# A change to a kernel

A Trainium2 kernel in Tile. Each change is traced through the code before it is run; then its result is given, and at the end why.

## The inputs

From the reference program:

~~~python
kernel_name = 'mk_seq_postln_d1_jaxref_r8_c759ae'
_drawn_inputs = setup_inputs
def setup_inputs(seed: int=0):
    np.random.seed(seed)
    _w = jnp.asarray
    def _L0_attn_setup():
        import jax, jax.numpy as jnp
        import numpy as np
        D_MODEL = 128
        N_HEADS = 16
        WINDOW = 32
        SEQ = 512
        BATCH = 1
        NEG_INF = -1e+30
        key = jax.random.key(seed)
        ks = jax.random.split(key, 5)
        scale = 0.02
        inp = {'x': jax.random.normal(ks[0], (BATCH, SEQ, D_MODEL), jnp.float32)}
        for i, name in enumerate(['Wq', 'Wk', 'Wv', 'Wo']):
            inp[name] = jax.random.normal(ks[1 + i], (D_MODEL, D_MODEL), jnp.float32) * scale
        for name in ['bq', 'bk', 'bv', 'bo']:
            inp[name] = jnp.zeros((D_MODEL,), jnp.float32)
        return inp
    _L0_attn_in = _L0_attn_setup()
    def _L0_ffn_setup():
        import jax, jax.numpy as jnp
        import numpy as np
        B, S, D, E, F, TOP_K = (4, 256, 128, 8, 512, 2)
        key = jax.random.key(seed)
        k0, k1, k2, k3 = jax.random.split(key, 4)
        init = lambda k, shape, fan: (jax.random.normal(k, shape, jnp.float32) / np.sqrt(fan)).astype(jnp.float32)
        return {'x': jax.random.normal(k0, (B, S, D), jnp.float32), 'gate_w': init(k1, (D, E), D), 'w1': init(k2, (E, D, F), D), 'b1': jnp.zeros((E, F), jnp.float32), 'w2': init(k3, (E, F, D), F), 'b2': jnp.zeros((E, D), jnp.float32)}
    _L0_ffn_in = _L0_ffn_setup()
    _d = {'L0_attn_x': _L0_attn_in['x'], 'L0_attn_Wq': _L0_attn_in['Wq'], 'L0_attn_bq': _L0_attn_in['bq'], 'L0_attn_Wk': _L0_attn_in['Wk'], 'L0_attn_bk': _L0_attn_in['bk'], 'L0_attn_Wv': _L0_attn_in['Wv'], 'L0_attn_bv': _L0_attn_in['bv'], 'L0_attn_Wo': _L0_attn_in['Wo'], 'L0_attn_bo': _L0_attn_in['bo'], 'L0_ffn_gate_w': _L0_ffn_in['gate_w'], 'L0_ffn_w1': _L0_ffn_in['w1'], 'L0_ffn_b1': _L0_ffn_in['b1'], 'L0_ffn_w2': _L0_ffn_in['w2'], 'L0_ffn_b2': _L0_ffn_in['b2']}
    _x0 = _d['L0_attn_x']
    _d['L0_attn_x'] = jax.random.normal(jax.random.fold_in(jax.random.key(seed), 1), (32, 256, 128), dtype=_x0.dtype)
    del _x0
    return _d
def setup_inputs(seed=0):
    import zlib
    import numpy as np
    out = dict(_drawn_inputs(seed))
    spreads = {'L0_attn_bq': (0.0, 0.8),
     'L0_attn_bk': (0.0, 0.8),
     'L0_attn_bv': (0.0, 0.1),
     'L0_attn_bo': (0.0, 0.1),
     'L0_ffn_b1': (0.0, 0.1),
     'L0_ffn_b2': (0.0, 0.1)}
    factors = {'L0_attn_Wq': 7.801, 'L0_attn_Wk': 7.443}
    for name, (base, spread) in spreads.items():
        noise = np.random.default_rng([zlib.crc32(name.encode()), seed]).standard_normal(out[name].shape)
        drawn = base * np.exp(spread * noise) if base else spread * noise
        out[name] = jnp.asarray(drawn.astype(out[name].dtype))
    for name, factor in factors.items():
        out[name] = (out[name] * factor).astype(out[name].dtype)
    return out
~~~

## The kernel

This version passes the check below. Parts that the changes do not touch are left out, as marked.

~~~python
# ... lines 1 to 3 stand in the diff
import concourse.tile as tile
from concourse import mybir
from concourse.bass import ts
from concourse.masks import make_identity
from concourse._compat import with_exitstack
F32 = mybir.dt.float32
# ... lines 10 to 15 stand in the diff
AX = mybir.AxisListType
PSUM = bass.MemoryType.PSUM
P = 128
TB = 512
NT = TB // P
W = 32
NEG = -1.0e30
# ... lines 23 to 83 stand in the diff
    tc: tile.TileContext,
    x: bass.AP,
    Wq: bass.AP,
    bq: bass.AP,
    Wk: bass.AP,
    bk: bass.AP,
    Wv: bass.AP,
    bv: bass.AP,
    Wo: bass.AP,
    bo: bass.AP,
# ... lines 94 to 99 left out
):
    nc = tc.nc
    B, S, D = x.shape
    E, _, F = w1.shape
    H = 16
    HD = D // H
    HG = P // W
    NG = H // HG
    NB = S // W
    NBLK = B * S // TB
    FC = F // P
    DE = D + E
    WC = F + FC * D + FC + D
    SCALE = 1.0 / math.sqrt(HD)
    xf = x.rearrange("b s d -> (b s) d").rearrange("(n j p) d -> n p j d", j=NT, p=P)
    of = out.rearrange("b s d -> (b s) d").rearrange("(n j p) d -> n p j d", j=NT, p=P)
    const = ctx.enter_context(tc.tile_pool(name="const", bufs=1))
    io = ctx.enter_context(tc.tile_pool(name="io", bufs=3))
    p1 = ctx.enter_context(tc.tile_pool(name="p1", bufs=1))
    p2 = ctx.enter_context(tc.tile_pool(name="p2", bufs=2))
    p3 = ctx.enter_context(tc.tile_pool(name="p3", bufs=3))
    small = ctx.enter_context(tc.tile_pool(name="small", bufs=3))
    keep = ctx.enter_context(tc.tile_pool(name="keep", bufs=1))
    wpool = ctx.enter_context(tc.tile_pool(name="wpool", bufs=6))
    dram = ctx.enter_context(tc.tile_pool(name="dram", bufs=1, space=bass.MemoryType.DRAM))
# ... lines 125 to 128 left out
    segs = []
    for n in SEGMENTS:
        R = n * TB // P + 2
        nt = E * R + E
# ... lines 133 to 138 left out
    seg_of = [g for g in segs for _ in range(g["n"])]
    assert len(seg_of) == NBLK
    xt = {}
    def load_x(i):
        xt[i] = io.tile([P, NT, D], F32, tag="x", name=f"x_{i}")
        nc.sync.dma_start(xt[i], xf[i])
    load_x(0)
    NR = E * FC + 4
    rows = const.tile([NR, P], F32, name="rows")
    nc.scalar.dma_start(rows[0 : E * FC, :], b1.rearrange("e (c f) -> (e c) f", f=P))
    for n, src in enumerate((bq, bk, bv, bo)):
# ... lines 150 to 156 left out
    for t, src in ((wq_sb, Wq), (wk_sb, Wk), (wv_sb, Wv), (wog[:, 0:D], Wo), (gate_sb, gate_w)):
        nc.sync.dma_start(t, src)
    wcat = dram.tile([E, P, WC], F32, name="wcat")
# ... lines 160 to 179 left out
    qmask = const.tile([P, HG], F32, name="qmask")
# ... lines 181 to 191 left out
    bq_c, bk_c, bv_c, bo_c = (biases[:, E * FC + n : E * FC + n + 1] for n in range(4))
    bqm = const.tile([P, HG], F32, name="bqm")
# ... lines 194 to 278 left out
    for g in segs:
# ... lines 280 to 282 left out
        base = const.tile([P, E + 1], F32, name=f"base_{g['first']}")
# ... lines 284 to 286 left out
        done = const.tile([1, E + 1], F32, name=f"done_{g['first']}")
        nc.gpsimd.iota(done, pattern=[[g["R"] // 2, E + 1]], base=0, channel_multiplier=0,
                       allow_small_or_imprecise_dtypes=True)
        g["done"] = done
    bank = ps_y.tile([P, 2 * 2 * P], F32, name="bank")
    xT_bank = bank[:, 0 : 2 * P]
    y_bank = bank[:, 2 * P :].rearrange("p (n d) -> p n d", d=D)
    issued = {}
    def apart(engine, dma, others, reason):
        if issued.get(engine) in others:
            engine.nop()
        ins = issued[engine] = dma()
        for o in others:
            tc.declare_no_dep(ins.ins, o.ins, reason=reason)
        return ins
# ... lines 302 to 318 stand in the diff
        nc.tensor.matmul(t[:, 0, :], wq_sb, d["xT"], start=True, stop=True)
        nc.tensor.matmul(t[:, 1, :], wk_sb, d["xT"], start=True, stop=True)
        for j in range(NT):
            nc.tensor.matmul(
                t[:, 2 + j // 2, (j % 2) * DE : (j % 2 + 1) * DE], d["xT"][:, ts(j, P)], wvg,
# ... lines 324 to 346 stand in the diff
    def v_in(i, h):
        nc.sync.dma_start(
            v_bds[i % 2][h * W : (h + 1) * W, :, h * W : (h + 1) * W],
            st[i]["vd"][:, h * W : (h + 1) * W].rearrange("(n k) c -> k n c", k=W),
        )
    def x_bias(i):
        vx = st[i]["vx"]
        xb = p2.tile([P, NT, DE], F32, tag="xb", name=f"xb_{i}")
        nc.gpsimd.tensor_tensor(xb[:, :, 0:D], xt[i], bcast(brow[:, 0:D], 1, NT), ALU.add)
        nc.gpsimd.tensor_tensor(
            xb[:, :, D:DE], vx[:, :, D:DE], bcast(brow[:, D:DE], 1, NT), ALU.add
        )
        st[i]["xb"] = xb
    def scores(i, u):
# ... lines 361 to 368 left out
        for n in range(NB):
            t0 = u * S + n * W
            for g in range(NG):
                rows_g = slice(g * W, (g + 1) * W)
                if n == 0:
                    keys = bcast(d["kT"][rows_g, t0 : t0 + W], 1, 2)
                else:
                    keys = d["kT"][rows_g, t0 - W : t0 + W]
# ... lines 377 to 382 left out
    def greatest(i, u, half):
        d = st[i]
        d["mx", u, half] = small.tile([P, 2 * NB], F32, tag="mx", name=f"mx_{i}_{u}_{half}")
        src = d["s_ps", u][:, 2 * half : 2 * half + 2].rearrange("p g n k -> p (g n) k")
        nc.vector.tensor_reduce(d["mx", u, half], src, AX.X, ALU.max)
    def less_max(i, u, half):
        d = st[i]
        gs = slice(2 * half, 2 * half + 2)
        nc.vector.tensor_tensor(
            d["s", u][:, gs].rearrange("p g n k -> p (g n) k"),
            d["s_ps", u][:, gs].rearrange("p g n k -> p (g n) k"),
            bcast(d["mx", u, half], 2, 2 * W), ALU.subtract,
        )
    def exps(i, u, half):
        s = st[i]["s", u][:, 2 * half : 2 * half + 2].rearrange("p g n k -> p (g n k)")
        nc.scalar.activation(s, s, AF.Exp, scale=SCALE)
    def transposed(i, u, half):
        gs = slice(2 * half, 2 * half + 2)
        if half == 0:
            st[i]["pT", u] = p1.tile([P, NG, NB * 2 * W], F32, tag="pT", name=f"pT_{i}_{u}")
        nc.vector.transpose(
            st[i]["pT", u][:, gs].rearrange("p g k -> p (g k)"),
            st[i]["s", u][:, gs].rearrange("p g n k -> p (g n k)"),
        )
    def weighted(i, u):
        d = st[i]
        a = ps([P, 2, S], f"a_ps_{i}_{u}")
        pT = d["pT", u]
# ... lines 411 to 416 left out
                )
        for n in range(NB):
            v = v_bds[i % 2][:, u * NB + n, :].rearrange("p (c g) -> p g c", g=NG)
            for g in range(NG):
                cols = min(2 * W, S - n * W)
                nc.tensor.matmul(
                    a[g * W : (g + 1) * W, 0, n * W : n * W + cols], v[:, g],
                    pT[:, g, (2 * n + 1) * W : (2 * n + 1) * W + cols],
                    start=False, stop=(n == NB - 1), skip_group_check=True,
                )
# ... lines 427 to 433 stand in the diff
    def scaled(i, u):
        aT = p1.tile([P, S], F32, tag="aT", name=f"aT_{i}_{u}")
        nc.vector.tensor_tensor(aT, st[i]["a", u][:, 0, :], st[i]["r", u], ALU.mult)
        st[i]["aT", u] = aT
    def output(i, u):
        d = st[i]
        t = ps([P, 2, DE], f"o_ps_{i}_{u}")
        for j in range(2):
            nc.tensor.matmul(t[:, j, :], d["aT", u][:, ts(j, P)], wog, start=True, stop=True)
        d["o", u] = t
    def residual(i, u):
# ... lines 445 to 451 stand in the diff
        for j in range(n):
            nc.vector.bn_stats(bn[:, j, :], src[:, j, 0:D])
            nc.vector.bn_aggr(mv[:, j, :], bn[:, j, :])
        return mv
    def root(mv, n, name):
        rstd = small.tile([P, n], F32, tag="rstd", name=f"rstd_{name}")
        nc.gpsimd.tensor_scalar(rstd, mv[:, :, 1], EPS, None, ALU.add)
        nc.gpsimd.tensor_tensor(rstd, rstd, minus_half[:, 0:n], ALU.pow)
        return rstd
    def rooted(i, u):
        st[i]["rstd", u] = root(st[i]["mv", u], 2, f"a{i}_{u}")
    def normed(i, u):
        d = st[i]
        if u == 0:
            d["x1"] = keep.tile([P, NT, D], F32, name=f"x1_{i}")
            d["lg"] = small.tile([P, NT, E], F32, tag="lg", name=f"lg_{i}")
        js = slice(2 * u, 2 * u + 2)
        xr, mv, rstd = d["xr", u], d["mv", u], d["rstd", u]
# ... lines 470 to 480 stand in the diff
        d = st[i]
        full = [P, NT, E]
        lg = d["lg"]
        kk = tiny(i, [P, 2, NT, E], "kk")
        def first_of_greatest(vals, n):
            m = tiny(i, [P, NT], f"m{n}")
            nc.vector.tensor_reduce(m, vals, AX.X, ALU.max)
            k = kk[:, n - 1]
            nc.vector.tensor_tensor(k, vals, bcast(m, 2, E), ALU.is_equal)
# ... lines 490 to 502 left out
        d.update(kk=kk, mb=mb, gap=gap)
    def ranks(i):
        mb = st[i]["mb"]
        r_ps = ps([P, NT + 1, E], f"r_ps_{i}")
        nc.tensor.matmul(
            r_ps[:, 0:NT, :], cnt_w[:, 0, :], mb, start=True, stop=False, skip_group_check=True
        )
        for j in range(NT):
            nc.tensor.matmul(
                r_ps[:, j + 1 : NT + 1, :], cnt_w[:, 1, :], bcast(mb[:, j, :], 1, NT - j),
                start=False, stop=(j == NT - 1), skip_group_check=True,
            )
        st[i]["r_ps"] = r_ps
    def place(i):
# ... lines 517 to 525 left out
        rows = keep.tile([P, 2, NT], I32, name=f"rows_{i}")
# ... lines 527 to 529 left out
    def scatter(i, j, n):
        d, g = st[i], seg_of[i]
        ins = apart(
            nc.gpsimd,
            lambda: nc.gpsimd.indirect_dma_start(
                g["xs"], bass.IndirectOffsetOnAxis(ap=d["rows"][:, n, j : j + 1], axis=0),
                d["x1"][:, j, :], None,
            ),
            g["scatters"] + g["reads"], "rows of their own",
        )
        g["scatters"] = g["scatters"] + [ins]
        d["scattered"] = g["scatters"]
    def share(i):
# ... lines 543 to 552 stand in the diff
        d, g = st[i], seg_of[i]
        rows = P if last else 2 * P
        m = d["m"][last]
        row = [1, E + 1]
        q = tiny(i, row, "q")
        shift = (rows - 1) / (2 * rows)
        nc.vector.tensor_scalar(
            q, g["base"][0:1], 1.0 / rows, shift if last else -shift, ALU.mult, ALU.add
        )
# ... lines 562 to 565 left out
            nc.vector.scalar_tensor_tensor(a, g["done"], -2.0, q, ALU.mult, ALU.add)
        else:
            nc.vector.tensor_tensor(a, q, g["done"], ALU.subtract)
# ... lines 569 to 580 left out
        sel = tiny(i, [1, 2, RMAX], f"sel{int(last)}", I32)
# ... lines 582 to 590 left out
        if last:
            tail = tiny(i, [1, E], "tail", I32)
            nc.vector.tensor_copy(tail, g["base"][0:1, 0:E])
            for e in range(E):
                r = nc.values_load(
                    tail[0:1, e : e + 1], engines=[SP], min_val=0, max_val=(g["nt"] - 1) * P,
                    skip_runtime_bounds_check_because="counts of a segment's tokens bound it",
                )
                ins = apart(
                    nc.sync, lambda: nc.sync.dma_start(g["xs"][bass.ds(r, P), :], zero_t),
                    g["scatters"] + g["reads"], "rows after all tokens of the expert",
                )
                g["scatters"] = g["scatters"] + [ins]
            d["scattered"] = g["scatters"]
        else:
            dn = tiny(i, row, "dn")
            nc.vector.tensor_tensor(dn, a, c, ALU.subtract)
            nc.vector.tensor_scalar(dn, dn, float(m), 0.0, ALU.add, ALU.max)
            nc.vector.tensor_tensor(dn, dn, a, ALU.min)
# ... lines 610 to 651 stand in the diff
        for c in range(2):
            f = ts(2 * half + c, P)
            if p["k"] == 2:
                nc.tensor.matmul(h_ps[:, c, :], p["ws"][0][:, f], p["xT"], start=True, stop=True)
                continue
            for n in range(p["nt"]):
                nc.tensor.matmul(
                    h_ps[:, c, ts(n, P)], p["ws"][n][:, f], p["xT"][:, ts(n, P)],
                    start=True, stop=True,
                )
    def gelu(p, half):
        if half == 0:
            p["h"] = p2.tile([P, FC, 2 * P], F32, tag="h", name=f"h_{p['name']}")
        for c in range(2):
            b = F + FC * D + 2 * half + c
            if p["k"] == 2:
                parts = [(slice(0, 2 * P), p["ws"][0])]
            else:
                parts = [(slice(n * P, (n + 1) * P), p["ws"][n]) for n in range(p["nt"])]
            for cols, w in parts:
                nc.scalar.activation(
                    p["h"][:, 2 * half + c, cols], p["h_ps"][half][:, c, cols], AF.Gelu,
                    bias=w[:, b : b + 1],
                )
    def down(p):
        y_ps = y_bank
        for n in range(p["nt"]):
            for c in range(FC):
                nc.tensor.matmul(
                    y_ps[:, n, :], p["h"][:, c, ts(n, P)],
                    p["ws"][n][:, F + c * D : F + (c + 1) * D],
                    start=(c == 0), stop=(c == FC - 1),
                )
        p["y_ps"] = y_ps
# ... lines 686 to 698 left out
    def stored(p, n):
        g, k = seg_of[p["i"]], p["k"]
        dst = g["ys"].rearrange("(t k p) d -> t p k d", k=k, p=P)[bass.ds(p["ids"][n], 1)]
        ins = apart(
# ... lines 703 to 708 left out
        )
        g["writes"].append(ins)
    def gather(i, j, n):
        d, g = st[i], seg_of[i]
        if (j, n) == (0, 0):
            d["yg"] = p2.tile([P, NT, 2, D], F32, tag="yg", name=f"yg_{i}")
        ins = nc.gpsimd.indirect_dma_start(
            d["yg"][:, j, n, :].bitcast(I32), None, g["ys"],
            bass.IndirectOffsetOnAxis(ap=d["rows"][:, n, j : j + 1], axis=0),
# ... lines 718 to 772 stand in the diff
        n = i - g["first"] + 1
        m = certain(n) - certain(n - 1)
# ... lines 775 to 879 stand in the diff
    "L0_ffn_w2", "L0_ffn_b2",
]
def kernel(**inputs):
    import numpy as _np
    import concourse.bacc as _bacc
    import concourse.tile as _tile
    from concourse import mybir as _mybir
    from concourse.bass_utils import run_bass_kernel_spmd as _run
    nc = _bacc.Bacc("TRN2", target_bir_lowering=False, num_devices=1)
    arrays, args = {}, []
    for name in _INS:
# ... lines 891 to 893 left out
        args.append(nc.dram_tensor(f"in_{name}_dram", a.shape, dt, kind="ExternalInput").ap())
    shape = tuple(inputs["L0_attn_x"].shape)
    args.append(nc.dram_tensor("out_0_dram", shape, _mybir.dt.float32, kind="ExternalOutput").ap())
# ... lines 897 to 900 left out
~~~

## The check

Each version is built for the chip and then run in the instruction-level simulator with its race detector on. The run must end, and the outputs must be finite and agree with the reference within bounds. A version can fail by a data race, a semaphore race, a deadlock, NaN or inf, wrong values, a read of memory that it has not written, or a refusal by the build. The simulator fills memory that was never written with NaN and refuses most reads of bytes that still belong to an earlier tile. Tile gives a tile its slot at its first write; tiles of one tag take their slots in the order in which the code first writes them, while other ready work may be reordered; a deadlock over slots is found when the kernel is built.

## Change 1, to the kernel above

~~~diff
--- before.py
+++ after.py
@@ -1,3 +1,4 @@
+import heapq
 import math
 from contextlib import ExitStack
 import concourse.bass as bass
@@ -10,6 +11,10 @@
 BF16 = mybir.dt.bfloat16
 I32 = mybir.dt.int32
 SP = mybir.EngineType.SP
+PE = mybir.EngineType.PE
+ACT = mybir.EngineType.Activation
+DVE = mybir.EngineType.DVE
+POOL = mybir.EngineType.Pool
 AFTER = mybir.DependencyInfo(mybir.DependencyClass.Sync, mybir.DependencyReason.DATA)
 AF = mybir.ActivationFunctionType
 ALU = mybir.AluOpType
@@ -23,61 +28,86 @@
 EPS = 1e-5
 RMAX = 21
 SEGMENTS = (8, 5, 3)
-UNIT = 18.27
-WHEN = dict(
-    load_x=-73.35,
-    x_transposed=-24.07,
-    project=-8.8,
-    projected=-7.0,
-    v_out=-4.32,
-    v_in=9.25,
-    x_bias=7.59,
-    scores=-3.61,
-    greatest=(2.5, 2.58),
-    less_max=(3.7, 4.56),
-    exps=(5.77, 6.72),
-    transposed=(7.8, 11.23),
-)
-THEN = dict(
-    weighted=2.24,
-    inverse=4.49,
-    scaled=6.3,
-    output=7.0,
-    residual=8.59,
-    rooted=11.6,
-    normed=13.38,
-    choose=13.5,
-    ranks=13.85,
-    place=15.29,
-    share=15.33,
-)
-SELECT = (-0.75, 8.68)
-SCATTER = (3.79, -2.93, 3.57, 20.66, 24.44, 15.22, 18.18, 15.6)
-GATHER = (2.67, 6.1, 8.85, 3.96, 11.68, 14.76, 14.3, 14.31)
-SLOTS = (5.5, 9.5, 13.42)
-PAIR = dict(
-    fetch=-12.77,
-    rows_transposed=-0.96,
-    up=(0.0, 0.6),
-    gelu=(1.82, 3.71),
-    down=4.4,
-    finish=5.82,
-    stored=(8.2, 7.2),
-)
-READY = 6.0
-AFTER_END = 4.54
-COMBINE = dict(
-    weigh=3.64,
-    summed=3.87,
-    conclude=10.49,
-    put_out=11.38,
-)
+RMAX = 21
+UNIT = 17.0
+DUE = dict(pair=0.0, down=0.0, fetch=-5.0, gather=20.0, scatter=0.0, project=-8.0, final=20.0, select=0.0, choose=0.0, then=0.0)
+SWITCH = 2.0
+ROUND_DUE = 36.0
 ROUND = 1.5 * 2.0**23
 def bcast(ap, axis, n):
     ap = ap.unsqueeze(axis)
     shape = list(ap.shape)
     shape[axis] = n
     return ap.to_broadcast(shape)
+class Plan:
+    LATENCY = {PE: 0.3, ACT: 0.15, DVE: 0.06, POOL: 0.15, SP: 0.05}
+    def __init__(self, **units):
+        self.free = dict(units)
+        self.stages, self.by_key = [], {}
+    def add(self, key, costs, run, needs=(), due=0.0, takes=(), gives=(), table=None, wait=0.0):
+        g = dict(
+            key=key, costs=costs, run=run, needs=list(needs), due=due, takes=takes, gives=gives,
+            table=table, wait=wait, n=len(self.stages), then=[],
+        )
+        self.stages.append(g)
+        self.by_key[key] = g
+    def order(self):
+        for g in self.stages:
+            g["missing"] = len(g["needs"])
+            for k in g["needs"]:
+                self.by_key[k]["then"].append(g)
+        engines = {e: None for g in self.stages for e in g["costs"]}
+        idle, ready = dict.fromkeys(engines, True), {e: [] for e in engines}
+        coming, out, table, count = [], [], None, 0
+        def later(t, what, x):
+            nonlocal count
+            count += 1
+            heapq.heappush(coming, (t, count, what, x))
+        for g in self.stages:
+            if not g["needs"]:
+                later(0.0, "ready", g)
+        while coming:
+            now = coming[0][0]
+            while coming and coming[0][0] <= now:
+                _, _, what, x = heapq.heappop(coming)
+                if what == "idle":
+                    idle[x] = True
+                elif what == "ready":
+                    for e in x["costs"]:
+                        ready[e].append(x)
+                else:
+                    for b in x["gives"]:
+                        self.free[b] += 1
+                    for g in x["then"]:
+                        g["missing"] -= 1
+                        if not g["missing"]:
+                            later(now, "ready", g)
+            for e in engines:
+                if not idle[e]:
+                    continue
+                best = None
+                for g in ready[e]:
+                    if all(self.free[b] >= g["takes"].count(b) for b in g["takes"]):
+                        at = g["due"] + SWITCH * (e is ACT and g["table"] not in (None, table))
+                        if best is None or (at, g["n"]) < best[0]:
+                            best = (at, g["n"]), g
+                if best is None:
+                    continue
+                g = best[1]
+                for o in g["costs"]:
+                    ready[o].remove(g)
+                for b in g["takes"]:
+                    self.free[b] -= 1
+                cost = g["costs"][e]
+                if e is ACT and g["table"] not in (None, table):
+                    cost, table = cost + 1.28, g["table"]
+                out.append((now, g, e))
+                idle[e] = False
+                later(now + cost, "idle", e)
+                later(now + cost + self.LATENCY[e] + g["wait"], "end", g)
+        stuck = {g["key"]: g["takes"] for r in ready.values() for g in r}
+        assert len(out) == len(self.stages), (stuck, self.free)
+        return out
 @with_exitstack
 def attention_moe_kernel(
     ctx: ExitStack,
@@ -302,17 +332,17 @@
     def after(ins, others, reason):
         for o in others:
             tc.add_manual_dep(ins.ins, o.ins.name, AFTER, reason=reason)
-    events = []
-    def at(t, f, *args):
-        events.append((t, len(events), f, args))
+    def copy(engine, out, in_):
+        nc.scalar.copy(out, in_) if engine is ACT else nc.vector.tensor_copy(out, in_)
     st = [dict() for _ in range(NBLK)]
     def x_transposed(i):
         t = ps([P, TB], f"x_ps_{i}")
         for j in range(NT):
             nc.tensor.transpose(t[:, ts(j, P)], xt[i][:, j, :], idn)
-        xT = p1.tile([P, TB], F32, tag="xT", name=f"xT_{i}")
-        nc.scalar.copy(xT, t)
-        st[i]["xT"] = xT
+        st[i]["x_ps"] = t
+    def x_copied(i, engine):
+        st[i]["xT"] = p1.tile([P, TB], F32, tag="xT", name=f"xT_{i}")
+        copy(engine, st[i]["xT"], st[i]["x_ps"])
     def project(i):
         d = st[i]
         t = ps_s.tile([P, NG, TB], F32, tag="s", name=f"qkv_ps_{i}")
@@ -324,23 +354,30 @@
                 start=True, stop=True,
             )
         d["qkv"] = t
-    def projected(i):
-        d = st[i]
-        t = d["qkv"]
-        q_bd = p1.tile([P, TB // W, HG, W], F32, tag="q_bd", name=f"q_bd_{i}")
-        for h in range(HG):
-            nc.scalar.activation(
-                q_bd[:, :, h, :], t[:, 0, :].rearrange("p (n q) -> p n q", q=W), AF.Identity,
-                bias=bqm[:, h : h + 1], scale=qmask[:, h : h + 1],
-            )
-        kT = p1.tile([P, TB], F32, tag="kT", name=f"kT_{i}")
-        nc.vector.tensor_scalar(kT, t[:, 1, :], bk_c, None, ALU.add)
-        vx = p1.tile([P, NT, DE], F32, tag="vx", name=f"vx_{i}")
-        nc.scalar.copy(
-            vx.rearrange("p (a b) c -> p a b c", b=2),
-            t[:, 2:4, 0 : 2 * DE].rearrange("p a (b c) -> p a b c", c=DE),
-        )
-        d.update(q_bd=q_bd, kT=kT, vx=vx)
+    def q_spread(i, h, engine):
+        d = st[i]
+        if "q_bd" not in d:
+            d["q_bd"] = p1.tile([P, TB // W, HG, W], F32, tag="q_bd", name=f"q_bd_{i}")
+        out = d["q_bd"][:, :, h, :]
+        in_ = d["qkv"][:, 0, :].rearrange("p (n q) -> p n q", q=W)
+        bias, scale = bqm[:, h : h + 1], qmask[:, h : h + 1]
+        if engine is ACT:
+            nc.scalar.activation(out, in_, AF.Identity, bias=bias, scale=scale)
+        else:
+            nc.vector.tensor_scalar(out, in_, scale, bias, ALU.mult, ALU.add)
+    def k_biased(i, engine):
+        kT = st[i]["kT"] = p1.tile([P, TB], F32, tag="kT", name=f"kT_{i}")
+        in_ = st[i]["qkv"][:, 1, :]
+        if engine is ACT:
+            nc.scalar.activation(kT, in_, AF.Identity, bias=bk_c)
+        else:
+            nc.vector.tensor_scalar(kT, in_, bk_c, None, ALU.add)
+    def v_copied(i, engine):
+        vx = st[i]["vx"] = p1.tile([P, NT, DE], F32, tag="vx", name=f"vx_{i}")
+        copy(
+            engine, vx.rearrange("p (a b) c -> p a b c", b=2),
+            st[i]["qkv"][:, 2:4, 0 : 2 * DE].rearrange("p a (b c) -> p a b c", c=DE),
+        )
     def v_out(i):
         vd = st[i]["vd"] = dram.tile([TB, D], F32, name=f"vd_{i}")
         nc.sync.dma_start(vd.rearrange("(j p) c -> p j c", p=P), st[i]["vx"][:, :, 0:D])
@@ -427,7 +464,6 @@
         d["a", u] = a
     def inverse(i, u):
         r = p2.tile([P, S], F32, tag="r", name=f"r_{i}_{u}")
-        nc.scalar.preload_act_table_set("natural_log_exp_and_others")
         nc.scalar.activation(r, st[i]["a", u][:, 1, :], AF.Ln)
         nc.scalar.activation(r, r, AF.Exp, scale=-1.0)
         st[i]["r", u] = r
@@ -445,7 +481,9 @@
         d = st[i]
         xr = p2.tile([P, 2, DE], F32, tag="xr", name=f"xr_{i}_{u}")
         nc.vector.tensor_tensor(xr, d["o", u], d["xb"][:, 2 * u : 2 * u + 2], ALU.add)
-        d["xr", u], d["mv", u] = xr, moments(xr, 2, f"a{i}_{u}")
+        d["xr", u] = xr
+    def measured(i, u):
+        st[i]["mv", u] = moments(st[i]["xr", u], 2, f"a{i}_{u}")
     def moments(src, n, name):
         bn = small.tile([P, n, 6], F32, tag="bn", name=f"bn_{name}")
         mv = small.tile([P, n, 2], F32, tag="mv", name=f"mv_{name}")
@@ -470,11 +508,20 @@
         nmr = small.tile([P, 2], F32, tag="nmr", name=f"nmr_{i}_{u}")
         nc.vector.scalar_tensor_tensor(nmr, mv[:, :, 0], -1.0, rstd, ALU.mult, ALU.mult)
         nc.vector.tensor_tensor(d["lg"][:, js, :], xr[:, :, D:DE], bcast(rstd, 2, E), ALU.mult)
+        d["nmr", u] = nmr
+    def applied(i, u, engine):
+        d = st[i]
+        xr, mv, rstd, nmr = (d[k, u] for k in ("xr", "mv", "rstd", "nmr"))
         for j in range(2):
-            nc.scalar.activation(
-                d["x1"][:, 2 * u + j, :], xr[:, j, 0:D], AF.Identity,
-                bias=nmr[:, j : j + 1], scale=rstd[:, j : j + 1],
-            )
+            out, in_ = d["x1"][:, 2 * u + j, :], xr[:, j, 0:D]
+            if engine is ACT:
+                nc.scalar.activation(
+                    out, in_, AF.Identity, bias=nmr[:, j : j + 1], scale=rstd[:, j : j + 1]
+                )
+            else:
+                nc.vector.tensor_scalar(
+                    out, in_, mv[:, j, 0:1], rstd[:, j : j + 1], ALU.subtract, ALU.mult
+                )
     def tiny(i, shape, tag, dtype=F32):
         return small.tile(shape, dtype, tag=tag, name=f"{tag}_{i}")
     def choose(i):
@@ -543,10 +590,13 @@
         d = st[i]
         th = tiny(i, [P, NT], "th")
         nc.scalar.activation(th, d["gap"], AF.Tanh, scale=0.5)
+        d["th"] = th
+    def shared(i):
+        th = st[i]["th"]
         c = keep.tile([P, NT, 2], F32, name=f"c_{i}")
         nc.vector.tensor_scalar(c[:, :, 0], th, 0.5, 0.5, ALU.mult, ALU.add)
         nc.vector.tensor_scalar(c[:, :, 1], th, -0.5, 0.5, ALU.mult, ALU.add)
-        d["c"] = c
+        st[i]["c"] = c
     def certain(n):
         return max(0, (n * 2 * TB - E * (2 * P - 1) + 2 * P - 1) // (2 * P))
     def select(i, last):
@@ -610,42 +660,41 @@
             nd = const.tile(row, F32, name=f"done_{i}_next")
             nc.vector.tensor_tensor(nd, dn, g["done"], ALU.add)
             g["done"] = nd
-    def fetch(p):
+    def fetch(p, n):
         i, g, sel = p["i"], seg_of[p["i"]], st[p["i"]]["sel"][p["k"] == 1]
-        d = st[i]
-        p["ws"], p["ids"] = [], []
-        xg = p3.tile([P, 2, D], F32, tag="xg", name=f"xg_{p['name']}")
-        p["xg"] = xg
-        k = p["k"]
-        for n, r in enumerate(p["rs"]):
-            e = nc.values_load(
-                sel[0:1, 0, r : r + 1], engines=[SP], min_val=0, max_val=E - 1,
-                skip_runtime_bounds_check_because="at most seven comparisons are summed",
-            )
-            w = wpool.tile([P, WC], F32, tag="w", name=f"w_{p['name']}_{n}")
-            nc.sync.dma_start(w, wcat[bass.ds(e, 1)].rearrange("o p f -> (o p) f"))
-            p["ws"] += [w] * k
-            t = nc.values_load(
-                sel[0:1, 1, r : r + 1], engines=[SP], min_val=0, max_val=g["nt"] // k - 1,
-                skip_runtime_bounds_check_because="counts of a segment's tokens bound it",
-            )
-            p["ids"].append(t)
-            src = g["xs"].rearrange("(t k p) d -> t p k d", k=k, p=P)[bass.ds(t, 1)]
-            ins = apart(
-                nc.sync,
-                lambda: nc.sync.dma_start(
-                    xg[:, n * k : (n + 1) * k, :], src.rearrange("o p k d -> (o p) k d")
-                ),
-                [o for o in g["scatters"] if o not in d["scattered"]], "later tokens",
-            )
-            after(ins, d["scattered"], "rows of the tile")
-            g["reads"].append(ins)
+        r, k = p["rs"][n], p["k"]
+        if n == 0:
+            p["xg"] = p3.tile([P, 2, D], F32, tag="xg", name=f"xg_{p['name']}")
+        e = nc.values_load(
+            sel[0:1, 0, r : r + 1], engines=[SP], min_val=0, max_val=E - 1,
+            skip_runtime_bounds_check_because="at most seven comparisons are summed",
+        )
+        w = wpool.tile([P, WC], F32, tag="w", name=f"w_{p['name']}_{n}")
+        nc.sync.dma_start(w, wcat[bass.ds(e, 1)].rearrange("o p f -> (o p) f"))
+        p["ws"] += [w] * k
+        t = nc.values_load(
+            sel[0:1, 1, r : r + 1], engines=[SP], min_val=0, max_val=g["nt"] // k - 1,
+            skip_runtime_bounds_check_because="counts of a segment's tokens bound it",
+        )
+        p["ids"].append(t)
+        src = g["xs"].rearrange("(t k p) d -> t p k d", k=k, p=P)[bass.ds(t, 1)]
+        known = st[i]["scattered"]
+        ins = apart(
+            nc.sync,
+            lambda: nc.sync.dma_start(
+                p["xg"][:, n * k : (n + 1) * k, :], src.rearrange("o p k d -> (o p) k d")
+            ),
+            [o for o in g["scatters"] if o not in known], "later tokens",
+        )
+        after(ins, known, "rows of the tile")
+        g["reads"].append(ins)
     def rows_transposed(p):
         t = xT_bank
         for n in range(p["nt"]):
             nc.tensor.transpose(t[:, ts(n, P)], p["xg"][:, n, :], idn)
+    def rows_copied(p, engine):
         p["xT"] = p3.tile([P, 2 * P], F32, tag="xTm", name=f"xTm_{p['name']}")
-        nc.scalar.copy(p["xT"][:, 0 : p["nt"] * P], t[:, 0 : p["nt"] * P])
+        copy(engine, p["xT"][:, 0 : p["nt"] * P], xT_bank[:, 0 : p["nt"] * P])
     def up(p, half):
         h_ps = ps_h.tile([P, 2, 2 * P], F32, tag="h", name=f"h_ps_{p['name']}_{half}")
         p["h_ps"][half] = h_ps
@@ -718,55 +767,123 @@
         )
         issued[nc.gpsimd] = ins
         after(ins, g["writes"], "rows of all tiles")
-    def weigh(i):
+    def weigh(i, engine):
         d = st[i]
         flat = d["yg"].rearrange("p j n d -> p (j n) d")
-        nc.gpsimd.tensor_tensor(
-            flat, flat, bcast(d["c"].rearrange("p j n -> p (j n)"), 2, D), ALU.mult
-        )
-    def summed(i):
-        d = st[i]
-        acc = p2.tile([P, NT, D], F32, tag="acc", name=f"acc_{i}")
-        nc.vector.tensor_tensor(acc, d["yg"][:, :, 0, :], d["yg"][:, :, 1, :], ALU.add)
-        nc.vector.tensor_tensor(acc, acc, d["x1"], ALU.add)
-        d["acc"], d["mvf"] = acc, moments(acc, NT, f"f{i}")
-    def conclude(i):
-        d = st[i]
-        acc, mv = d["acc"], d["mvf"]
-        rstd = root(mv, NT, f"f{i}")
-        o = io.tile([P, NT, D], F32, tag="o", name=f"o_{i}", bufs=2)
-        for j in range(NT):
-            nc.gpsimd.tensor_scalar(
-                o[:, j, :], acc[:, j, :], mv[:, j, 0:1], rstd[:, j : j + 1],
-                ALU.subtract, ALU.mult,
+        eng = nc.gpsimd if engine is POOL else nc.vector
+        eng.tensor_tensor(flat, flat, bcast(d["c"].rearrange("p j n -> p (j n)"), 2, D), ALU.mult)
+    def summed(i, engine):
+        d = st[i]
+        acc = d["acc"] = p2.tile([P, NT, D], F32, tag="acc", name=f"acc_{i}")
+        eng = nc.gpsimd if engine is POOL else nc.vector
+        eng.tensor_tensor(acc, d["yg"][:, :, 0, :], d["yg"][:, :, 1, :], ALU.add)
+    def last_moments(i):
+        d = st[i]
+        nc.vector.tensor_tensor(d["acc"], d["acc"], d["x1"], ALU.add)
+        d["mvf"] = moments(d["acc"], NT, f"f{i}")
+    def last_root(i):
+        st[i]["rstdf"] = root(st[i]["mvf"], NT, f"f{i}")
+    def last_bias(i):
+        d = st[i]
+        nmr = d["nmrf"] = small.tile([P, NT], F32, tag="nmrf", name=f"nmrf_{i}")
+        nc.vector.scalar_tensor_tensor(
+            nmr, d["mvf"][:, :, 0], -1.0, d["rstdf"], ALU.mult, ALU.mult
+        )
+    def conclude(i, j, engine):
+        d = st[i]
+        if "out" not in d:
+            d["out"] = io.tile([P, NT, D], F32, tag="o", name=f"o_{i}", bufs=2)
+        out, in_ = d["out"][:, j, :], d["acc"][:, j, :]
+        scale = d["rstdf"][:, j : j + 1]
+        if engine is ACT:
+            nc.scalar.activation(
+                out, in_, AF.Identity, bias=d["nmrf"][:, j : j + 1], scale=scale
             )
-        d["out"] = o
+        else:
+            eng = nc.gpsimd if engine is POOL else nc.vector
+            eng.tensor_scalar(out, in_, d["mvf"][:, j, 0:1], scale, ALU.subtract, ALU.mult)
     def put_out(i):
         nc.sync.dma_start(of[i], st[i]["out"])
+    plan = Plan(
+        s=1, m=1, h=2, xT_bank=1, y_bank=1,
+        x=2, xT=1, q_bd=1, kT=1, vx=1, v_bd=2, xb=2, sc=1, pT=1, r=2, aT=1, xr=2,
+        w=6, xg=3, xTm=3, hs=2, y=2, yg=2, acc=2, o=2,
+    )
+    add = plan.add
     for i in range(NBLK):
-        t0 = 2 * UNIT * i
+        t = 2 * UNIT * i
+        g = seg_of[i]
         if i:
-            at(t0 + WHEN["load_x"], load_x, i)
-        for f in (x_transposed, project, projected, v_out, x_bias):
-            at(t0 + WHEN[f.__name__], f, i)
+            add(("load_x", i), {SP: 0.39}, lambda i=i: load_x(i), due=t - 60, takes=("x",), wait=2.5)
+        tp = t + DUE["project"]
+        add(("x_transposed", i), {PE: 0.66}, lambda i=i: x_transposed(i),
+            [("load_x", i)] if i else [], tp, ("m", "xT"))
+        add(("x_copied", i), {ACT: 0.6, DVE: 0.7}, lambda e, i=i: x_copied(i, e),
+            [("x_transposed", i)], tp, (), ("m",))
+        add(("project", i), {PE: 2.65}, lambda i=i: project(i), [("x_copied", i)], tp, ("s",), ("xT",))
+        parts = [("q", i, h) for h in range(HG)]
         for h in range(HG):
-            at(t0 + WHEN["v_in"] + 0.3 * h, v_in, i, h)
+            add(("q", i, h), {ACT: 0.77, DVE: 0.77}, lambda e, i=i, h=h: q_spread(i, h, e),
+                [("project", i)], tp, ("q_bd",) if h == 0 else (), ())
+        for h in range(1, HG):
+            plan.by_key["q", i, h]["needs"].append(("q", i, 0))
+        add(("k", i), {DVE: 0.75, ACT: 0.65}, lambda e, i=i: k_biased(i, e),
+            [("project", i)], tp, ("kT",))
+        add(("v", i), {ACT: 0.61, DVE: 0.75}, lambda e, i=i: v_copied(i, e),
+            [("project", i)], tp, ("vx",))
+        parts += [("k", i), ("v", i)]
+        add(("spread", i), {SP: 0.0}, None, parts, tp, (), ("s",))
+        add(("v_out", i), {SP: 0.38}, lambda i=i: v_out(i), [("v", i)], tp, wait=2.2)
+        for h in range(HG):
+            add(("v_in", i, h), {SP: 0.48}, lambda i=i, h=h: v_in(i, h), [("v_out", i)], tp,
+                ("v_bd",) if h == 0 else (), wait=2.2)
+            if h:
+                plan.by_key["v_in", i, h]["needs"].append(("v_in", i, 0))
+        add(("x_bias", i), {POOL: 1.5}, lambda i=i: x_bias(i), [("v", i)], tp + 4, ("xb",), ("vx", "x"))
+        plan.by_key["x_bias", i]["needs"].append(("v_out", i))
         for u in range(2):
-            t = t0 + UNIT * u
-            at(t, scores, i, u)
+            ts_ = t + UNIT * u
+            k = (i, u)
+            add(("scores", *k), {PE: 2.35}, lambda k=k: scores(*k), [("spread", i)], ts_, ("s",),
+                ("q_bd", "kT") if u else ())
             for half in range(2):
-                for f in (greatest, less_max, exps, transposed):
-                    at(t + WHEN[f.__name__][half], f, i, u, half)
-            t += UNIT
-            for f in (weighted, inverse, scaled, output, residual, rooted, normed):
-                at(t + THEN[f.__name__], f, i, u)
-        for f in (choose, ranks, place, share):
-            at(t + THEN[f.__name__], f, i)
-        t += UNIT
-        for last in (False, True):
-            at(t + SELECT[last], select, i, last)
-        for n, s in enumerate(SCATTER):
-            at(t + s, scatter, i, n // 2, n % 2)
+                kh = (i, u, half)
+                add(("greatest", *kh), {DVE: 1.23}, lambda kh=kh: greatest(*kh), [("scores", *k)], ts_)
+                add(("less_max", *kh), {DVE: 1.23}, lambda kh=kh: less_max(*kh),
+                    [("greatest", *kh)] + [("less_max", i, u, 0)] * half, ts_,
+                    () if half else ("sc",), ("s",) if half else ())
+                add(("exps", *kh), {ACT: 1.04}, lambda kh=kh: exps(*kh), [("less_max", *kh)], ts_,
+                    table="exp")
+                add(("transposed", *kh), {DVE: 1.23}, lambda kh=kh: transposed(*kh),
+                    [("exps", *kh)] + [("transposed", i, u, 0)] * half, ts_,
+                    () if half else ("pT",), ("sc",) if half else ())
+            tw = ts_ + DUE["then"]
+            add(("weighted", *k), {PE: 2.2}, lambda k=k: weighted(*k),
+                [("transposed", *k, 1)] + [("v_in", i, h) for h in range(HG)], tw, ("m", "r", "aT"),
+                ("pT", "v_bd") if u else ("pT",))
+            add(("inverse", *k), {ACT: 0.8}, lambda k=k: inverse(*k), [("weighted", *k)], tw,
+                table="exp")
+            add(("scaled", *k), {DVE: 0.42}, lambda k=k: scaled(*k), [("inverse", *k)], tw, (),
+                ("m", "r"))
+            add(("output", *k), {PE: 0.47}, lambda k=k: output(*k), [("scaled", *k)], tw, ("m",), ("aT",))
+            add(("residual", *k), {DVE: 0.41}, lambda k=k: residual(*k),
+                [("output", *k), ("x_bias", i)], tw, ("xr",), ("m", "xb") if u else ("m",))
+            add(("measured", *k), {DVE: 0.92}, lambda k=k: measured(*k), [("residual", *k)], tw)
+            add(("rooted", *k), {POOL: 0.96}, lambda k=k: rooted(*k), [("measured", *k)], tw)
+            add(("normed", *k), {DVE: 0.34}, lambda k=k: normed(*k), [("rooted", *k)], tw)
+            add(("applied", *k), {ACT: 0.6, DVE: 0.7}, lambda e, k=k: applied(*k, e),
+                [("normed", *k)], tw, (), ("xr",))
+        td = tw + DUE["choose"]
+        add(("choose", i), {DVE: 2.3}, lambda i=i: choose(i), [("normed", i, 0), ("normed", i, 1)], td)
+        add(("ranks", i), {PE: 0.2}, lambda i=i: ranks(i), [("choose", i)], td, ("m",))
+        add(("place", i), {DVE: 1.0}, lambda i=i: place(i),
+            [("ranks", i)] + [("place", i - 1)] * (i > 0), td, (), ("m",))
+        add(("share", i), {ACT: 0.2}, lambda i=i: share(i), [("choose", i)], td + 10, table="gelu")
+        add(("shared", i), {DVE: 0.32}, lambda i=i: shared(i), [("share", i)], td + 10)
+        for j in range(NT):
+            for n in range(2):
+                add(("scatter", i, j, n), {POOL: 1.26}, lambda i=i, j=j, n=n: scatter(i, j, n),
+                    [("place", i), ("applied", i, j // 2)], td + DUE["scatter"], wait=1.8)
     pairs = []
     for i in range(NBLK):
         g = seg_of[i]
@@ -775,105 +892,95 @@
         rest = 2 * TB // P * n + E - 1 - 2 * certain(n) if n == g["n"] else 0
         assert max(m, rest) <= RMAX
         st[i].update(m={False: m, True: rest}, sel={})
+        t = 2 * UNIT * i + ROUND_DUE
+        last = [("place", i)]
+        for end, count in ((False, m), (True, rest)):
+            if count:
+                add(("select", i, end), {DVE: 2.6 if end else 2.1},
+                    lambda i=i, end=end: select(i, end), last, t + DUE["select"])
+                last = [("select", i, end)]
+        if last[0][0] == "select" and i + 1 < NBLK:
+            plan.by_key["place", i + 1]["needs"].append(last[0])
         rounds = [([r], 2) for r in range(m)]
         rounds += [(list(range(r, min(r + 2, rest))), 1) for r in range(0, rest, 2)]
-        for rs, k in rounds:
-            pairs.append(dict(
-                i=i, rs=rs, k=k, nt=len(rs) * k, name=f"{i}_{k}_{rs[0]}", h_ps={},
-                ready=UNIT * (2 * i + 4) + READY,
-            ))
-    events = [e for e in events if not (e[2] is select and st[e[3][0]]["m"][e[3][1]] == 0)]
-    slots = [UNIT * n + s for n in range(2 * NBLK + 2) for s in SLOTS]
-    slots += [slots[-1] + AFTER_END * (n + 1) for n in range(len(pairs))]
+        for n, (rs, k) in enumerate(rounds):
+            p = dict(i=i, rs=rs, k=k, nt=len(rs) * k, name=f"{i}_{k}_{rs[0]}", h_ps={}, ws=[], ids=[])
+            p["due"] = t + n * 2 * UNIT / max(5, len(rounds)) if i + 1 < NBLK else t + n * 4
+            pairs.append(p)
+    before = None
     for p in pairs:
-        while slots[0] < p["ready"]:
-            slots.pop(0)
-        t = p["t"] = slots.pop(0)
-        known = UNIT * (2 * p["i"] + 3) + max(SCATTER + SELECT) + 0.1
-        at(max(t + PAIR["fetch"], known), fetch, p)
-        at(t + PAIR["rows_transposed"], rows_transposed, p)
+        i, k, nt, name = p["i"], p["k"], p["nt"], p["name"]
+        due = p["due"] + DUE["pair"]
+        prev = lambda what: [(what, before["name"])] if before else []
+        scattered = [
+            ("scatter", b, j, n) for b in range(seg_of[i]["first"], i + 1)
+            for j in range(NT) for n in range(2)
+        ]
+        full = nt / 2
+        fetched = []
+        for n in range(len(p["rs"])):
+            first = [("fetch", before["name"], len(before["rs"]) - 1)] if before and n == 0 else fetched[-1:]
+            add(("fetch", name, n), {SP: 1.35}, lambda p=p, n=n: fetch(p, n),
+                [("select", i, k == 1)] + scattered + first, due + DUE["fetch"],
+                ("w", "xg") if n == 0 else ("w",), wait=3.5)
+            fetched.append(("fetch", name, n))
+        add(("rows_transposed", name), {PE: 0.33 * full}, lambda p=p: rows_transposed(p),
+            fetched + prev("rows_transposed"), due, ("xT_bank",), ("xg",))
+        add(("rows_copied", name), {ACT: 0.37, DVE: 0.42}, lambda e, p=p: rows_copied(p, e),
+            [("rows_transposed", name)], due, ("xTm",), ("xT_bank",))
         for half in range(2):
-            at(t + PAIR["up"][half], up, p, half)
-            at(t + PAIR["gelu"][half], gelu, p, half)
-        at(t + PAIR["down"], down, p)
-        at(t + PAIR["finish"], finish_pair, p)
+            last = [("up", name, 0)] if half else [(("up", before["name"], 1))] if before else []
+            add(("up", name, half), {PE: 0.9 * full}, lambda p=p, half=half: up(p, half),
+                [("rows_copied", name)] + last, due, ("h",), ("xTm",) if half else ())
+            add(("gelu", name, half), {ACT: 0.95 if k == 2 else 1.45 * full},
+                lambda p=p, half=half: gelu(p, half),
+                [("up", name, half)] + [("gelu", name, 0)] * half, due,
+                () if half else ("hs",), ("h",), table="gelu")
+        dd = due + DUE["down"]
+        add(("down", name), {PE: 1.8 * full}, lambda p=p: down(p),
+            [("gelu", name, 0), ("gelu", name, 1)] + prev("down"), dd, ("y_bank",), ("hs",))
+        add(("finish", name), {DVE: 0.42 if k == 2 else 0.57 * full}, lambda p=p: finish_pair(p),
+            [("down", name)], dd, ("y",), ("y_bank",) + ("w",) * len(p["rs"]))
         for n in range(len(p["rs"])):
-            at(t + PAIR["stored"][n], stored, p, n)
-    t_last = 0
-    for g in segs:
-        end = max(p["t"] for p in pairs if seg_of[p["i"]] is g) + PAIR["stored"][1] + 3
-        t = max(end, t_last)
-        for i in range(g["first"], g["first"] + g["n"]):
-            if t < UNIT * (2 * NBLK + 2):
-                u = math.ceil(t / UNIT)
-                u += u % 2
-                times = [UNIT * u + s for s in GATHER]
-            else:
-                times = [t + 1.3 * n for n in range(2 * NT)]
-            for n, s in enumerate(times):
-                at(s, gather, i, n // 2, n % 2)
-            for f in (weigh, summed, conclude, put_out):
-                at(times[-1] + COMBINE[f.__name__], f, i)
-            t = times[-1] + 1.0
-        t_last = t
-    needs = {
-        project: [x_transposed], projected: [project], v_out: [projected], x_bias: [projected],
-        scores: [projected], greatest: [scores], less_max: [greatest], exps: [less_max],
-        transposed: [exps], inverse: [weighted], scaled: [inverse], output: [scaled],
-        residual: [output, x_bias], rooted: [residual], normed: [rooted], ranks: [choose],
-        place: [ranks], share: [choose],
-    }
-    done = set()
-    def all_done(f, *keys):
-        for key in keys:
-            assert (f, *key) in done, (f.__name__, key)
-    halves = [(u, half) for u in range(2) for half in range(2)]
+            add(("stored", name, n), {SP: 0.36}, lambda p=p, n=n: stored(p, n),
+                [("finish", name)], dd, (), ("y",) if n + 1 == len(p["rs"]) else (), wait=2.2)
+            if n:
+                plan.by_key["stored", name, n]["needs"].append(("stored", name, n - 1))
+        before = p
+    for i in range(NBLK):
+        g = seg_of[i]
+        wrote = [
+            ("stored", p["name"], n) for p in pairs if seg_of[p["i"]] is g for n in range(len(p["rs"]))
+        ]
+        t = 2 * UNIT * (g["first"] + g["n"] + i - g["first"]) + DUE["gather"]
+        for n in range(2 * NT):
+            add(("gather", i, n), {POOL: 1.26}, lambda i=i, n=n: gather(i, n // 2, n % 2),
+                wrote + [("gather", i, 0)] * (n > 0) + [("gather", i - 1, 7)] * (i > 0 and n == 0),
+                t, ("yg",) if n == 0 else (), wait=1.8)
+        tf = t + DUE["final"]
+        add(("weigh", i), {POOL: 1.9, DVE: 1.25}, lambda e, i=i: weigh(i, e),
+            [("gather", i, n) for n in range(2 * NT)] + [("shared", i)], tf)
+        add(("summed", i), {POOL: 1.27, DVE: 0.68}, lambda e, i=i: summed(i, e), [("weigh", i)], tf,
+            ("acc",), ("yg",))
+        add(("last_moments", i), {DVE: 2.5}, lambda i=i: last_moments(i), [("summed", i)], tf)
+        add(("last_root", i), {POOL: 1.31}, lambda i=i: last_root(i), [("last_moments", i)], tf)
+        add(("last_bias", i), {DVE: 0.16}, lambda i=i: last_bias(i), [("last_root", i)], tf)
+        for j in range(NT):
+            add(("conclude", i, j), {ACT: 0.3, DVE: 0.34, POOL: 0.79},
+                lambda e, i=i, j=j: conclude(i, j, e),
+                [("last_bias", i)] + [("conclude", i, 0)] * (j > 0), tf,
+                ("o",) if j == 0 else (), ())
+        add(("put_out", i), {SP: 0.39}, lambda i=i: put_out(i), [("conclude", i, j) for j in range(NT)],
+            tf, (), ("o", "acc"), wait=2.2)
+    table = None
     with tc.manual_schedule():
-        for _, _, f, args in sorted(events, key=lambda e: e[:2]):
-            a = args if isinstance(args[0], int) else (args[0]["name"], *args[1:])
-            for g in needs.get(f, ()):
-                all_done(g, a[: 1 if g in (x_transposed, project, projected, x_bias) else 2])                     if g not in (greatest, less_max, exps) else all_done(g, a)
-            i = a[0]
-            if f is weighted:
-                all_done(transposed, (*a, 0), (*a, 1))
-                all_done(v_in, *((i, h) for h in range(HG)))
-            elif f is v_in:
-                all_done(v_out, (i,))
-                if i >= 2:
-                    all_done(weighted, (i - 2, 1))
-            elif f is choose:
-                all_done(normed, (i, 0), (i, 1))
-            elif f is select:
-                all_done(place, (i,))
-                assert (place, i + 1) not in done
-                if a[1] and st[i]["m"][False]:
-                    all_done(select, (i, False))
-            elif f is scatter:
-                all_done(place, (i,))
-            elif f is fetch:
-                p = args[0]
-                all_done(select, (p["i"], p["k"] == 1))
-                for b in range(seg_of[p["i"]]["first"], p["i"] + 1):
-                    all_done(scatter, *((b, j, n) for j in range(NT) for n in range(2)))
-            elif f is gather:
-                for p in pairs:
-                    if seg_of[p["i"]] is seg_of[i]:
-                        all_done(stored, *((p["name"], n) for n in range(len(p["rs"]))))
-            elif f is weigh:
-                all_done(gather, *((i, j, n) for j in range(NT) for n in range(2)))
-                all_done(share, (i,))
-            elif f is summed:
-                all_done(weigh, (i,))
-            elif f is conclude:
-                all_done(summed, (i,))
-            elif f is down:
-                all_done(gelu, (i, 0), (i, 1))
-            elif f is finish_pair:
-                all_done(down, (i,))
-            elif f is gelu:
-                all_done(up, a)
-            f(*args)
-            done.add((f, *a))
+        for _, g, engine in plan.order():
+            if engine is ACT and g["table"] not in (None, table):
+                table = g["table"]
+                if table == "exp":
+                    nc.scalar.preload_act_table_set("natural_log_exp_and_others")
+            if g["run"]:
+                g["run"](engine) if len(g["costs"]) > 1 else g["run"]()
 _INS = [
     "L0_attn_x", "L0_attn_Wq", "L0_attn_bq", "L0_attn_Wk", "L0_attn_bk", "L0_attn_Wv",
     "L0_attn_bv", "L0_attn_Wo", "L0_attn_bo", "L0_ffn_gate_w", "L0_ffn_w1", "L0_ffn_b1",
~~~

### Trace

1. Hunks in order.
 - Imports and constants: `heapq`, engine names, `DUE`; the time tables go.
 - `Plan`: a list scheduler with counted resources; touches no memory.
 - `x_transposed` splits off `x_copied` (tag `xT`, the `ps` bank); `projected` becomes `q_spread`, `k_biased`, `v_copied` (`q_bd`, `kT`, `vx`).
 - `inverse` loses its preload; the emitting loop gains one.
 - `residual`/`measured`, `normed`/`applied` and `share`/`shared` are splits (`mv`, `nmr`, `x1`, `th`).
 - `fetch` works per tile (`w`, `xg`, registers on SP); `rows_copied` is split off.
 - Finals are split with an engine choice (`acc`, `mv`, `rstd`, new tag `nmrf`, `o`).
 - The schedule becomes `add(...)` stages, emitted in `plan.order()`.

2. Does `order()` emit every stage after its needs? "end" is pushed at `now + cost + LATENCY + wait`, and only that decrements `missing`. A stage enters `out` later than the end of each need, so emission is a linear extension. Needs appended afterwards (`plan.by_key["q", i, h]["needs"].append(...)`) count, since `missing` is set inside `order()`. `("place", i + 1)` exists by the pairs loop. Heap ties stop at the unique `count`. `spread` has `run=None` and is skipped by `if g["run"]`. Two-engine stages take `e` first and are called with `engine`; single ones are called bare. All keys and names resolve.

3. Can the plan stick, tripping `assert len(out) == len(self.stages)`? The tightest ring is `s=1`, `q_bd=1`: `project(i)` holds `s` until `spread(i)`, whose `q` needs `q_bd`, given only by `scores(i-1,1)`, which also takes `s`. Were `project(i)` to win `s` first, it would lock. For i=1: `scores(0,0)` due 0, `scores(0,1)` due 17, `project(1)` due 34-8=26. When `spread(0)` ends, `s` is freed and both scores become ready at the same `now`, because the inner loop drains events with time `<= now`. PE then picks 0; after `less_max(0,0,1)` frees `s`, it picks 17 before 26. For i=15 the offsets are the same, 493 against 502. The smaller due closes the ring.

4. The `m=1` ring: `weighted` takes m, r and aT at once; `scaled` gives m and r; `output` takes m and gives aT; `residual` gives m. `residual` also needs `x_bias(i)`, whose `xb` (2) is returned by `residual(i-2,1)`, an earlier due. `ranks(i)` holds m until `place(i)`, which needs `place(i-1)` and the last select of i-1, both without m once `ranks(i-1)` ran, and that has the smaller due. `x_copied` returns m unconditionally. No ring remains.

5. Do the counts match real slots? A tile first written while all slots have readers later in the order could deadlock.
 - `x=2` against `io` bufs 3: block 0 loads outside the plan and its `x_bias` still gives one, so at most three are live.
 - `vx` is given at `x_bias`, which needs `v_out`; both readers have ended.
 - `pT`, `aT`, `r`, `xb`, `xr`, `yg` and `acc` follow their pools (p1=1, p2=2). `acc` is given only at `put_out`, after its last reader.
 - `w=6`, given `len(p["rs"])` times at `finish`, after gelu and down; three `xg` with two `w` each make six, and fetches are chained.
 - `h=2` and `hs=2` return at gelu and down.
 - The allocations of the score tile `sc` and of `y` are left out; their bufs cannot be checked.

6. Tags outside the plan, in `small` with 3 bufs. `mx`: two live per score tile, closed by `s=1`. `sel0`/`sel1` live from select to the last fetch of a block; rounds per block are 0,1,4,4,..., spaced 34/5=6.8. Segment 0's end has 4 plus 11 rounds (rest 71-50=21), and the next blocks have 0 and 1, so the backlog drains within about two blocks.

7. `mv` and `rstd` are shared by attention and finals. Attention can hold up to two (`xr=2`, until `applied`), finals up to two (`acc=2`), four against three. Can the order reach four? A final holds `mv` from `last_moments` through `last_root`, `last_bias` and `conclude`. `last_moments(i+1)` has a due 34 above `last_bias(i)`, and its gathers cost 8×1.26≈10 on Pool. `last_root(i)` is due at t+20, before gather(i+1) at t+34. Conclude has three engines to choose from. Attention's second holder needs `measured(i,1)` before `applied(i,0)`, about 17 units apart with the latter first in priority. Four at once needs both coincidences. The plan has no count forbidding it, so this stays a possible deadlock, not a shown one.

8. DRAM races. `fetch` uses `known = st[i]["scattered"]` and declares the rest independent as "later tokens". Its needs list every scatter of blocks first..i, so all were issued. `known` is `g["scatters"]` at block i's last scatter; an earlier block's scatter emitted after that would be misfiled. Pool takes the smallest due, and block b's are 34 per block earlier; `place` is chained, and `applied(b,1)` lagging a whole block is not seen. Zero tails: `select(last)` before the scatters leaves them in the list for the later update; after them it resets `scattered` itself. k==1 fetches need that select. Gathers need all `stored` and carry `after(ins, g["writes"], ...)`.

9. `base`: `select(i)` must precede `place(i+1)`; `last[0]` is appended to that stage's needs, and a True select follows the False one. Block 0 has m=0 and no select, so nothing is needed.

10. Operands. `q_spread` on DVE multiplies by `scale` then adds `bias`, as ACT does; two fp32 `[P,1]` scalars, PSUM in, SBUF out. `applied` on DVE does (x-mean)*rstd, ACT does x*rstd+nmr: equal. Pool variants (`weigh`, `summed`, `conclude`) touch SBUF only, so the PSUM ban in the Trainium skill's GPSIMD reference is kept. `conclude` on ACT reads `nmrf`, written by `last_bias`, a need.

11. The shared `bank`: `rows_transposed` may now fall near `down`, and a starting write clears the bank's bits, as the Trainium skill's PSUM page states. Each `down` stage issues its four-step groups contiguously on PE, so no transpose lands between c=0 and c=3. A PE write beside an ACT or DVE read is two engines on one tile, which Tile orders.

12. Tables: a move to "exp" preloads the joint set; Identity and Copy are fillers in every set. A missed preload would cost a load, not values, since a load precedes an activation needing one. Space grows only by `nmrf`, three small tiles.

13. Weighing: no certain fault was found. The riskiest new access is the `mv` write in `moments`, closed only by due order and `xr=2`/`acc=2`; deadlock there is the main alternative, then a misfiled scatter. The forecast is that the run ends with matching values.

Verdict before the run: it passes the check (chance of passing: 77 in 100).

### Result

The version passed the check.

## Why change 1 passed

A near version deadlocked:

~~~text
DeadlockException: Deadlock detected!
Tile x_4_346 (needed by I-347, InstDMACopy from kernel.py::174) is waiting for a slot of tag 'x' of pool 'io' (bufs=3); all of that tag's slots are held by x_1_269, x_2_271, x_3_273.
If the tiles on a line above must be live at the same time, raise bufs= for their tag or give some of them another tag.
  line 1004, in kernel: with _tile.TileContext(nc) as tc:
~~~

From that version to this one:

~~~diff
--- before.py
+++ after.py
@@ -807,5 +807,5 @@
     plan = Plan(
         s=1, m=1, h=2, xT_bank=1, y_bank=1,
-        x=3, xT=1, q_bd=1, kT=1, vx=1, v_bd=2, xb=2, sc=1, pT=1, r=2, aT=1, xr=2,
+        x=2, xT=1, q_bd=1, kT=1, vx=1, v_bd=2, xb=2, sc=1, pT=1, r=2, aT=1, xr=2,
         w=6, xg=3, xTm=3, hs=2, y=2, yg=2, acc=2, o=2,
     )
~~~

The only count that differs between the two versions is the one behind `takes=("x",)`. Pool `io` has `bufs=3`, but `load_x(0)` runs before the plan exists and takes no unit, while `x_bias(0)` still gives `"x"` back. Three slots less the one already filled is `x=2`, the plan's starting stock. Loads 1 and 2 use it up, and `load_x(3)` can be emitted only after `x_bias(0)`, `load_x(4)` only after `x_bias(1)`. Within a block `x_bias` is the last printed reader of `xt[i]`, after `x_transposed`, so a slot's old tile has no reader left later in the order.

The near version had `x=3`. The plan then counted four tiles against three slots and let `load_x(4)` out while `x_1`, `x_2` and `x_3` were unread to the end; the message names exactly those holders for `x_4`. The load is an `nc.sync.dma_start`. Likely, work queued behind it on SP, such as `v_out` or `v_in`, was needed before `x_bias(1)` could free `x_1`; the message does not name that link.

The deciding rule, from the message and the code: under `tc.manual_schedule()` a counted resource that starts above the tag's `bufs` less the tiles already held outside the plan can let out a first write that waits for a slot, and the build deadlocks if that slot's last reader depends on work queued behind the write.

On a chip. No chip run of this version is shown, and a pass in the simulator leaves that open.

The trace in hindsight. Step 5 decided it: it set `x=2` against the three `io` slots, counted block 0's load outside the plan and got three live tiles, the very count the near version broke.

Step 7 is false in "`last_moments(i+1)` has a due 34 above `last_bias(i)`". The due is 34 × (n + i) plus constants, so it drops across segments: from 15 to 13 multiples at i=7 to 8 (68 lower), from 17 to 16 at 12 to 13 (34 lower). The chain on `("gather", i - 1, 7)` still keeps the gathers in order. For the same reason step 7's "before gather(i+1) at t+34" fails at those two steps: there gather(i+1) is due at t-68 and t-34, ahead of `last_root(i)` at t+20.

The clean build settles step 7's `mv` deadlock for this order, and the slots of `sc` and `y`, which step 5 left open on unprinted lines. Step 8's misfiled scatter did not show in the simulated run.

To carry over. When a kernel moves to a planned emission order with counted slots, compare each starting count with the tag's `bufs` less the tiles still held when planning starts, and check that the giving stage comes no earlier than the tile's last reader.
